# First raw-Bass version: banded window attention, batch-norm folding and a gathered 8-head product-key expert layer, all hand-synchronised

A Trainium2 kernel in raw Bass, reviewed for correctness before it was run.

## The reference

~~~python
import numpy as np
import jax
import jax.numpy as jnp
def _softmax(x, axis=-1):
    return jax.nn.softmax(x, axis=axis)
def _gelu(x):
    return jax.nn.gelu(x, approximate=True)
def _silu(x):
    return jax.nn.silu(x)
def _sigmoid(x):
    return jax.nn.sigmoid(x)
def _layernorm(x, axis=-1, eps=1e-05):
    m = jnp.mean(x, axis=axis, keepdims=True)
    v = jnp.var(x, axis=axis, keepdims=True)
    return (x - m) / jnp.sqrt(v + eps)
def _scatter_add(tgt, idx, src, axis=0):
    return tgt.at[idx].add(src)
def _segment_sum(src, seg, n):
    return jax.ops.segment_sum(src, seg, n)
kernel_name = 'mk_seq_preln_d1_jaxref_r4_1765f0'
def setup_inputs(seed: int=0):
    np.random.seed(seed)
    _w = jnp.asarray
    def _L0_attn_setup():
        import jax, jax.numpy as jnp
        import numpy as np
        H = 256
        W_CTX = 2
        def _local_attention(x, Wq, bq, Wk, bk, Wv, bv):
            B, S, Hd = x.shape
            Q = x @ Wq + bq
            K = x @ Wk + bk
            V = x @ Wv + bv
            w = W_CTX
            win = 2 * w + 1
            idx = jnp.arange(S)[:, None] + jnp.arange(-w, w + 1)[None, :]
            valid = (idx >= 0) & (idx < S)
            idx_c = jnp.clip(idx, 0, S - 1)
            Kw = K[:, idx_c]
            Vw = V[:, idx_c]
            scores = jnp.einsum('bsh,bswh->bsw', Q, Kw) / jnp.sqrt(jnp.float32(Hd))
            scores = jnp.where(valid[None], scores, -jnp.inf)
            probs = jax.nn.softmax(scores, axis=-1)
            return jnp.einsum('bsw,bswh->bsh', probs, Vw)
        key = jax.random.key(seed)
        ks = jax.random.split(key, 7)
        B, S = (4, 512)
        sd = 1.0 / np.sqrt(H)
        inp = {'sequence_output': jax.random.normal(ks[0], (B, S, H), dtype=jnp.float32), 'Wq': jax.random.uniform(ks[1], (H, H), jnp.float32, -sd, sd), 'bq': jax.random.uniform(ks[2], (H,), jnp.float32, -sd, sd), 'Wk': jax.random.uniform(ks[3], (H, H), jnp.float32, -sd, sd), 'bk': jax.random.uniform(ks[4], (H,), jnp.float32, -sd, sd), 'Wv': jax.random.uniform(ks[5], (H, H), jnp.float32, -sd, sd), 'bv': jax.random.uniform(ks[6], (H,), jnp.float32, -sd, sd)}
        return inp
    _L0_attn_in = _L0_attn_setup()
    def _L0_ffn_setup():
        import jax, jax.numpy as jnp
        import numpy as np
        B, S, H = (2, 256, 256)
        KD, NH, K = (128, 8, 8)
        NE = 16384
        NK = 64
        EPS = 1e-05
        key = jax.random.key(seed)
        ks = jax.random.split(key, 5)
        inputs = jax.random.normal(ks[0], (B, S, H), jnp.float32)
        bn_gamma = jnp.ones((H,), jnp.float32)
        bn_beta = jnp.zeros((H,), jnp.float32)
        w_q = jax.random.normal(ks[1], (2 * NH * KD, H), jnp.float32) * (1.0 / np.sqrt(H))
        keys_p = jax.random.normal(ks[2], (NH, NK, 2, KD), jnp.float32) * 0.02
        lim = float(np.sqrt(6.0 / (NE + H)))
        down = jax.random.uniform(ks[3], (NE, H), jnp.float32, -lim, lim)
        up = jax.random.uniform(ks[4], (NE, H), jnp.float32, -lim, lim)
        return {'inputs': inputs, 'bn_gamma': bn_gamma, 'bn_beta': bn_beta, 'w_q': w_q, 'keys_p': keys_p, 'down': down, 'up': up}
    _L0_ffn_in = _L0_ffn_setup()
    _d = {'L0_attn_sequence_output': _L0_attn_in['sequence_output'], 'L0_attn_Wq': _L0_attn_in['Wq'], 'L0_attn_bq': _L0_attn_in['bq'], 'L0_attn_Wk': _L0_attn_in['Wk'], 'L0_attn_bk': _L0_attn_in['bk'], 'L0_attn_Wv': _L0_attn_in['Wv'], 'L0_attn_bv': _L0_attn_in['bv'], 'L0_ffn_bn_gamma': _L0_ffn_in['bn_gamma'], 'L0_ffn_bn_beta': _L0_ffn_in['bn_beta'], 'L0_ffn_w_q': _L0_ffn_in['w_q'], 'L0_ffn_keys_p': _L0_ffn_in['keys_p'], 'L0_ffn_down': _L0_ffn_in['down'], 'L0_ffn_up': _L0_ffn_in['up']}
    _x0 = _d['L0_attn_sequence_output']
    _d['L0_attn_sequence_output'] = jax.random.normal(jax.random.fold_in(jax.random.key(seed), 1), (2, 4096, 256), dtype=_x0.dtype)
    del _x0
    return _d
def reference(L0_attn_sequence_output, L0_attn_Wq, L0_attn_bq, L0_attn_Wk, L0_attn_bk, L0_attn_Wv, L0_attn_bv, L0_ffn_bn_gamma, L0_ffn_bn_beta, L0_ffn_w_q, L0_ffn_keys_p, L0_ffn_down, L0_ffn_up):
    def _L0_attn_ref(sequence_output, Wq, bq, Wk, bk, Wv, bv):
        import jax, jax.numpy as jnp
        import numpy as np
        H = 256
        W_CTX = 2
        def _local_attention(x, Wq, bq, Wk, bk, Wv, bv):
            B, S, Hd = x.shape
            Q = x @ Wq + bq
            K = x @ Wk + bk
            V = x @ Wv + bv
            w = W_CTX
            win = 2 * w + 1
            idx = jnp.arange(S)[:, None] + jnp.arange(-w, w + 1)[None, :]
            valid = (idx >= 0) & (idx < S)
            idx_c = jnp.clip(idx, 0, S - 1)
            Kw = K[:, idx_c]
            Vw = V[:, idx_c]
            scores = jnp.einsum('bsh,bswh->bsw', Q, Kw) / jnp.sqrt(jnp.float32(Hd))
            scores = jnp.where(valid[None], scores, -jnp.inf)
            probs = jax.nn.softmax(scores, axis=-1)
            return jnp.einsum('bsw,bswh->bsh', probs, Vw)
        return _local_attention(sequence_output, Wq, bq, Wk, bk, Wv, bv)
    def _L0_ffn_ref(inputs, bn_gamma, bn_beta, w_q, keys_p, down, up):
        import jax, jax.numpy as jnp
        import numpy as np
        B, S, H = (2, 256, 256)
        KD, NH, K = (128, 8, 8)
        NE = 16384
        NK = 64
        EPS = 1e-05
        b, s, d = inputs.shape
        x = inputs.reshape(b * s, d)
        mean = x.mean(axis=0)
        var = x.var(axis=0)
        xn = (x - mean) * jax.lax.rsqrt(var + EPS) * bn_gamma + bn_beta
        xn = xn.reshape(b, s, d)
        q = (xn @ w_q.T).reshape(b, s, 2, NH, KD).transpose(2, 0, 1, 3, 4)
        sim = jnp.einsum('pbnhd,hkpd->pbnhk', q, keys_p)
        scores, idx = jax.lax.top_k(sim, K)
        all_scores = (scores[0][..., :, None] + scores[1][..., None, :]).reshape(b, s, NH, K * K)
        all_idx = (idx[0][..., :, None] * NK + idx[1][..., None, :]).reshape(b, s, NH, K * K)
        sc, pk = jax.lax.top_k(all_scores, K)
        indices = jnp.take_along_axis(all_idx, pk, axis=-1)
        wd = down[indices]
        hmid = jnp.einsum('bnd,bnhkd->bnhk', inputs, wd)
        hmid = jax.nn.sigmoid(sc) * jax.nn.gelu(hmid, approximate=False)
        wu = up[indices]
        return jnp.einsum('bnhk,bnhkd->bnd', hmid, wu)
    x = L0_attn_sequence_output
    x = x + _L0_attn_ref(_layernorm(x, axis=-1), L0_attn_Wq, L0_attn_bq, L0_attn_Wk, L0_attn_bk, L0_attn_Wv, L0_attn_bv)
    x = x + _L0_ffn_ref(_layernorm(x, axis=-1), L0_ffn_bn_gamma, L0_ffn_bn_beta, L0_ffn_w_q, L0_ffn_keys_p, L0_ffn_down, L0_ffn_up)
    return x
_drawn_inputs = setup_inputs
def setup_inputs(seed=0):
    import zlib
    import numpy as np
    out = dict(_drawn_inputs(seed))
    spreads = {'L0_ffn_bn_gamma': (1.0, 0.6), 'L0_ffn_bn_beta': (0.0, 0.8)}
    factors = {'L0_attn_bq': 8.0,
     'L0_attn_bk': 8.0,
     'L0_ffn_w_q': 8.0,
     'L0_ffn_keys_p': 8.0,
     'L0_ffn_down': 8.0,
     'L0_ffn_up': 8.0}
    for name, (base, spread) in spreads.items():
        noise = np.random.default_rng([zlib.crc32(name.encode()), seed]).standard_normal(out[name].shape)
        drawn = base * np.exp(spread * noise) if base else spread * noise
        out[name] = jnp.asarray(drawn.astype(out[name].dtype))
    for name, factor in factors.items():
        out[name] = (out[name] * factor).astype(out[name].dtype)
    return out
~~~

## The kernel

A first version; none has passed the check yet.

The kernel runs local attention over 33 overlapping 128-token windows and writes the residual and its layer norm to DRAM scratch, while GpSimd sums the batch-norm statistics. It folds the query projection and keys into one matrix, scales that by the batch norm, and takes a two-stage top 8 per head on VectorE. It then gathers joined down/up rows, forms the dot products against a copy of the token rows held in PSUM, and sums the weighted up rows on TensorE through diagonal matrices. Double buffers, per-slot DMA semaphores and loops over pairs of steps overlap the engines.

~~~python
import concourse.bass as bass
from concourse import mybir
from contextlib import ExitStack
def window_attention_peer_kernel(
    nc: bass.Bass,
    x: bass.AP,
    wq: bass.AP,
    bq: bass.AP,
    wk: bass.AP,
    bk: bass.AP,
    wv: bass.AP,
    bv: bass.AP,
    gamma: bass.AP,
    beta: bass.AP,
    w_query: bass.AP,
    keys_t: bass.AP,
    table: bass.AP,
    out: bass.AP,
):
    f32 = mybir.dt.float32
    u32 = mybir.dt.uint32
    ALU = mybir.AluOpType
    ACT = mybir.ActivationFunctionType
    AX = mybir.AxisListType
    P = 128
    NB, S, H = x.shape
    HC = H // P
    W = 2
    QS = P - 2 * W
    STEPS = (S - P) // QS + 1
    assert (STEPS - 1) * QS + P == S
    SCALE = float(H) ** -0.5
    EPS = 1e-5
    FAR = -1.0e30
    NH = 8
    K = 8
    NK = keys_t.shape[2]
    UNITS = 2 * NH
    TOKENS = NB * S
    TILES = TOKENS // P
    ctx = ExitStack()
    with ctx:
        def sb(name, shape, dt=f32):
            return ctx.enter_context(nc.sbuf_tensor(name, shape, dt))
        def sem(name):
            return ctx.enter_context(nc.semaphore(name))
        x_s = x.rearrange("b s d -> s b d")
        x2_d = nc.dram_tensor("x2_scratch", (NB, S, H), f32, kind="Internal").ap()
        ln2_d = nc.dram_tensor("ln2_scratch", (NB, S, H), f32, kind="Internal").ap()
        x2_s = x2_d.rearrange("b s d -> s b d")
        ln2_s = ln2_d.rearrange("b s d -> s b d")
        x2_t = x2_d.rearrange("b s d -> (b s) d")
        ln2_t = ln2_d.rearrange("b s d -> (b s) d")
        out_t = out.rearrange("b s d -> (b s) d")
        ident = sb("ident", [P, P])
        band = sb("band", [P, P])
        valid = sb("valid", [P, 3])
        iota8 = sb("iota8", [P, K])
        ones_row = sb("ones_row", [1, P])
        wq_sb = sb("wq_sb", [P, HC, H])
        wk_sb = sb("wk_sb", [P, HC, H])
        wv_sb = sb("wv_sb", [P, HC, H])
        bq_sb = sb("bq_sb", [P, HC])
        bk_sb = sb("bk_sb", [P, HC])
        bv_sb = sb("bv_sb", [P, H])
        gamma_sb = sb("gamma_sb", [P, HC])
        beta_sb = sb("beta_sb", [P, HC])
        fold = sb("fold", [P, HC, UNITS * NK])
        fold_n = sb("fold_n", [P, HC, UNITS * NK])
        fold_b = sb("fold_b", [1, UNITS * NK])
        rows = sb("rows", [P, NH, K, 2 * H])
        flat = rows[:, :, :, :].rearrange("p a b c -> p (a b c)")
        spot = [0]
        def shared(*dims):
            n = 1
            for d in dims:
                n *= d
            v = flat[:, spot[0]:spot[0] + n]
            spot[0] += n
            assert spot[0] <= NH * K * 2 * H
            names = "abcd"[:len(dims)]
            if len(dims) == 1:
                return v
            return v.rearrange(f"p ({' '.join(names)}) -> p {' '.join(names)}",
                               **{c: d for c, d in zip(names, dims)})
        wquery_sb = shared(UNITS, H)
        keys_sb = shared(UNITS, NK)
        xa = [shared(NB, H) for _ in range(2)]
        xr = [shared(NB, H) for _ in range(2)]
        ln = shared(NB, H)
        lnT = shared(HC, NB, P)
        qT = shared(HC, NB * P)
        kT = shared(HC, NB * P)
        v_sb = [shared(NB, H) for _ in range(2)]
        sm = shared(NB, P)
        pr = shared(NB, P)
        prT = shared(NB, P)
        x2 = [shared(NB, H) for _ in range(2)]
        ln2 = [shared(NB, H) for _ in range(2)]
        sq = shared(NB, H)
        acc = shared(3, 2, NB * H)
        bst = sb("bst", [P, 4, 6])
        mv = sb("mv", [P, 4, 2])
        veps = sb("veps", [P, 4])
        lnv = sb("lnv", [P, 4])
        y0 = sb("y0", [P, 4])
        y2 = sb("y2", [P, 4])
        y3 = sb("y3", [P, 4])
        y4 = sb("y4", [P, 4])
        rstd = sb("rstd", [P, 4])
        nmax = sb("nmax", [P, NB])
        rsum = [sb(f"rsum{i}", [P, NB]) for i in range(2)]
        rcp = sb("rcp", [P, NB])
        bs = sb("bs", [P, 12, HC])
        lnb = [sb(f"lnb{i}", [P, H]) for i in range(2)]
        xres = [sb(f"xres{i}", [P, H]) for i in range(2)]
        lnbT = sb("lnbT", [P, HC, P])
        top = sb("top", [P, UNITS, K])
        topi = sb("topi", [P, UNITS, K], u32)
        pair = sb("pair", [P, NH, K * K])
        best = sb("best", [P, NH, K])
        besti = sb("besti", [P, NH * K], u32)
        pos = sb("pos", [P, 2, NH * K], u32)
        hot = sb("hot", [P, 2, NH * K, K])
        hotv = sb("hotv", [P, 2, NH * K, K])
        part = sb("part", [P, 2, NH * K])
        idx = [sb(f"idx{i}", [P, NH * K], u32) for i in range(2)]
        sig = [sb(f"sig{i}", [P, NH * K]) for i in range(2)]
        hid = [sb(f"hid{i}", [P, NH * K]) for i in range(2)]
        erf = [sb(f"erf{i}", [P, NH * K]) for i in range(2)]
        gel = [sb(f"gel{i}", [P, NH * K]) for i in range(2)]
        coef = [sb(f"coef{i}", [P, NH * K]) for i in range(2)]
        diag = [sb(f"diag{i}", [P, K, P]) for i in range(2)]
        prod = sb("prod", [P, 4, H])
        outb = [sb(f"outb{i}", [P, H]) for i in range(2)]
        bank = [ctx.enter_context(nc.psum_tensor(f"bank{i}", [P, 512], f32)) for i in range(8)]
        ps_t = bank[0][:, :].rearrange("p (c b t) -> p c b t", c=HC, b=NB)
        ps_q = bank[1][:, :].rearrange("p (m t) -> p m t", m=HC)
        ps_k = bank[2][:, :].rearrange("p (m t) -> p m t", m=HC)
        ps_v = bank[3][:, :].rearrange("p (b d) -> p b d", b=NB)
        ps_s = bank[4][:, 0:NB * P].rearrange("p (b t) -> p b t", b=NB)
        ps_pt = bank[5][:, 0:NB * P].rearrange("p (b t) -> p b t", b=NB)
        ps_o = bank[6][:, :].rearrange("p (b d) -> p b d", b=NB)
        ps_f = bank[7]
        ps_st = bank[7][:, 0:4].rearrange("p (s c) -> p s c", s=2)
        ps_bt = bank[0][:, 0:HC * P].rearrange("p (c t) -> p c t", c=HC)
        ps_sim = [bank[1], bank[2]]
        ps_ln = [bank[3][:, i * H:(i + 1) * H] for i in range(2)]
        ps_y = [bank[4][:, 0:H], bank[5][:, 0:H]]
        weights_in = sem("weights_in")
        fold_in = sem("fold_in")
        xa_in = [sem(f"xa_in{i}") for i in range(2)]
        xr_in = [sem(f"xr_in{i}") for i in range(2)]
        x2_out = [sem(f"x2_out{i}") for i in range(2)]
        ln2_out = [sem(f"ln2_out{i}") for i in range(2)]
        lnb_in = [sem(f"lnb_in{i}") for i in range(2)]
        xres_in = [sem(f"xres_in{i}") for i in range(2)]
        rows_in = [sem(f"rows_in{h}") for h in range(NH)]
        out_done = [sem(f"out_done{i}") for i in range(2)]
        const_step = sem("const_step")
        const_ready = sem("const_ready")
        mv_set = sem("mv_set")
        bn_seen = sem("bn_seen")
        mv_ready = sem("mv_ready")
        veps_ready = sem("veps_ready")
        lnv_ready = sem("lnv_ready")
        seed_ready = sem("seed_ready")
        newton = sem("newton")
        rcp_ready = sem("rcp_ready")
        x2_ready = sem("x2_ready")
        ln_ready = sem("ln_ready")
        ln2_ready = sem("ln2_ready")
        v_ready = sem("v_ready")
        masked = sem("masked")
        nmax_ready = sem("nmax_ready")
        q_ready = sem("q_ready")
        k_ready = sem("k_ready")
        prT_ready = sem("prT_ready")
        lnT_ready = sem("lnT_ready")
        p_ready = sem("p_ready")
        t_done = sem("t_done")
        q_done = sem("q_done")
        k_done = sem("k_done")
        v_done = sem("v_done")
        pt_done = sem("pt_done")
        s_done = sem("s_done")
        o_done = sem("o_done")
        sq_ready = sem("sq_ready")
        stats_added = sem("stats_added")
        fold_done = sem("fold_done")
        fold_copied = sem("fold_copied")
        stat_done = sem("stat_done")
        bs_step = sem("bs_step")
        bs_veps = sem("bs_veps")
        bs_lnv = sem("bs_lnv")
        bs_seed = sem("bs_seed")
        shift_ready = sem("shift_ready")
        fold_n_ready = sem("fold_n_ready")
        shift_done = sem("shift_done")
        fold_b_ready = sem("fold_b_ready")
        bt_done = sem("bt_done")
        lnbT_ready = sem("lnbT_ready")
        psln_ready = sem("psln_ready")
        sim_done = sem("sim_done")
        top_ready = sem("top_ready")
        topi_ready = sem("topi_ready")
        pair_ready = sem("pair_ready")
        best_ready = sem("best_ready")
        besti_ready = sem("besti_ready")
        pos_ready = sem("pos_ready")
        hot_ready = sem("hot_ready")
        hotv_ready = sem("hotv_ready")
        part_ready = sem("part_ready")
        idx_ready = sem("idx_ready")
        sig_ready = sem("sig_ready")
        hid_ready = sem("hid_ready")
        erf_ready = sem("erf_ready")
        gel_ready = sem("gel_ready")
        coef_ready = sem("coef_ready")
        diag_ready = sem("diag_ready")
        rows_used = sem("rows_used")
        outb_ready = sem("outb_ready")
        block = ctx.enter_context(nc.Block())
        def known(i):
            return isinstance(i, int)
        def is_step(i):
            return not known(i) or 0 <= i < STEPS
        def is_tile(t):
            return not known(t) or 0 <= t < TILES
        def wait(eng, s, value):
            if not known(value) or value > 0:
                eng.wait_ge(s, value)
        def wait_apart(eng, s, value):
            if not known(value) or value > 0:
                eng.wait_ge(s, value)
                eng.nop(nofuse=True)
        def rounds(eng, first, last, body, regular_from, regular_to):
            for i in range(first, regular_from):
                body(i // 2, i % 2)
            with eng.Fori(regular_from // 2, (regular_to + 1) // 2) as half:
                body(half, 0)
                body(half, 1)
            for i in range(regular_to + 1, last + 1):
                body(i // 2, i % 2)
        A_FROM, A_TO = 4, 29
        B_FROM, B_TO = 4, 61
        @block.sync
        def _(sp):
            for dst, src in ((wq_sb, wq), (wk_sb, wk), (wv_sb, wv)):
                sp.dma_start(dst[:, :, :], src.rearrange("(c p) n -> p c n", p=P)).then_inc(weights_in, 16)
            sp.dma_start(bv_sb[:, :], bv.rearrange("(a n) -> a n", a=1).broadcast_to([P, H])).then_inc(weights_in, 16)
            for dst, src in ((bq_sb, bq), (bk_sb, bk), (gamma_sb, gamma), (beta_sb, beta)):
                sp.dma_start(dst[:, :], src.rearrange("(c p) -> p c", p=P),
                             allow_slow_non_contiguous=True).then_inc(weights_in, 16)
            def attention(half, par):
                i = 2 * half + par
                if is_step(i + 2):
                    wait(sp, ln_ready, i + 1)
                    sp.dma_start(xa[par], x_s[bass.ds(QS * (i + 2), P), :, :]).then_inc(xa_in[par], 16)
                if is_step(i - 1):
                    wait(sp, x2_ready, i - 2)
                    sp.dma_start(xr[1 - par], x_s[bass.ds(QS * (i - 1), P), :, :]).then_inc(xr_in[1 - par], 16)
                if is_step(i - 2):
                    n = i - 2
                    lo = 0 if known(n) and n == 0 else W
                    hi = P if known(n) and n == STEPS - 1 else P - W
                    wait(sp, x2_ready, n + 1)
                    sp.dma_start(x2_s[bass.ds(QS * n + lo, hi - lo), :, :], x2[par][lo:hi]).then_inc(x2_out[par], 16)
                    wait(sp, ln2_ready, n + 1)
                    sp.dma_start(ln2_s[bass.ds(QS * n + lo, hi - lo), :, :], ln2[par][lo:hi]).then_inc(ln2_out[par], 16)
            for i in (-2, -1):
                attention(i // 2, i % 2)
                if i == -2:
                    sp.dma_start(wquery_sb, w_query.rearrange("(u p) n -> p u n", p=P)).then_inc(fold_in, 16)
                    sp.dma_start(keys_sb, keys_t).then_inc(fold_in, 16)
            rounds(sp, 0, STEPS + 1, attention, A_FROM, A_TO)
            for par in range(2):
                n = (STEPS + 1 - par) // 2
                sp.wait_ge(x2_out[par], 16 * n)
                sp.wait_ge(ln2_out[par], 16 * n)
            def experts(half, par):
                t = 2 * half + par
                if is_tile(t + 1):
                    wait(sp, bt_done, t)
                    wait(sp, psln_ready, t)
                    sp.dma_start(lnb[1 - par][:, :], ln2_t[bass.ds(P * (t + 1), P), :]).then_inc(lnb_in[1 - par], 16)
                if is_tile(t):
                    wait(sp, outb_ready, t - 1)
                    sp.dma_start(xres[par][:, :], x2_t[bass.ds(P * t, P), :]).then_inc(xres_in[par], 16)
                if is_tile(t - 1):
                    wait(sp, outb_ready, t)
                    sp.dma_start(out_t[bass.ds(P * (t - 1), P), :], outb[1 - par][:, :]).then_inc(out_done[1 - par], 16)
            rounds(sp, -1, TILES, experts, B_FROM, B_TO)
            for par in range(2):
                sp.wait_ge(out_done[par], 16 * TILES // 2)
        @block.gpsimd
        def _(pool):
            g = nc.gpsimd
            g.memset(ident[:, :], 0.0).then_inc(const_step, 1)
            g.memset(band[:, :], 0.0).then_inc(const_step, 1)
            g.memset(valid[:, :], 1.0).then_inc(const_step, 1)
            g.memset(ones_row[:, :], 1.0).then_inc(const_step, 1)
            g.iota(iota8[:, :], [[1, K]], base=0, channel_multiplier=0,
                   allow_small_or_imprecise_dtypes=True).then_inc(const_step, 1)
            pool.wait_ge(const_step, 5)
            g.affine_select(out=ident[:, :], in_=ident[:, :], compare_op=ALU.not_equal, fill=1.0,
                            base=0, pattern=[[-1, P]], channel_multiplier=1).then_inc(const_step, 1)
            g.affine_select(out=band[:, :], in_=band[:, :], compare_op=ALU.is_ge, fill=FAR,
                            base=W, pattern=[[-1, P]], channel_multiplier=1).then_inc(const_step, 1)
            g.affine_select(out=valid[:, 0:2], in_=valid[:, 0:2], compare_op=ALU.is_ge, fill=0.0,
                            base=P - W - 1, pattern=[[0, 2]], channel_multiplier=-1).then_inc(const_step, 1)
            pool.wait_ge(const_step, 8)
            g.affine_select(out=band[:, :], in_=band[:, :], compare_op=ALU.is_ge, fill=FAR,
                            base=W, pattern=[[1, P]], channel_multiplier=-1).then_inc(const_step, 1)
            g.affine_select(out=valid[:, 1:3], in_=valid[:, 1:3], compare_op=ALU.is_ge, fill=0.0,
                            base=-W, pattern=[[0, 2]], channel_multiplier=1).then_inc(const_step, 1)
            pool.wait_ge(const_step, 10)
            g.memset(rcp[:, :], 1.0).then_inc(const_ready, 1)
            def batch_sums(half, par):
                n = 2 * half + par
                kind = 0 if known(n) and n == 0 else 2 if known(n) and n == STEPS - 1 else 1
                first = kind != 1 or (known(n) and n == 1)
                l2 = ln2[par].rearrange("p b d -> p (b d)")
                wait(pool, ln2_ready, n + 1)
                if first:
                    g.tensor_copy(acc[:, kind, 0, :], l2).then_inc(stats_added, 1)
                    g.tensor_tensor(acc[:, kind, 1, :], l2, l2, ALU.mult).then_inc(stats_added, 1)
                else:
                    wait(pool, stats_added, 2 * n)
                    g.tensor_tensor(sq.rearrange("p b d -> p (b d)"), l2, l2, ALU.mult).then_inc(sq_ready, 1)
                    g.tensor_tensor(acc[:, kind, 0, :], acc[:, kind, 0, :], l2, ALU.add).then_inc(stats_added, 1)
                    wait(pool, sq_ready, n - 1)
                    g.tensor_tensor(acc[:, kind, 1, :], acc[:, kind, 1, :],
                                    sq.rearrange("p b d -> p (b d)"), ALU.add).then_inc(stats_added, 1)
            rounds(pool, 0, STEPS - 1, batch_sums, 4, 31)
            def gather(half, par):
                t = 2 * half + par
                wait_apart(pool, idx_ready, t + 1)
                for h in range(NH):
                    wait_apart(pool, rows_used, NH * (t - 1) + h + 1)
                    for k in range(K):
                        g.indirect_dma_start(
                            out=rows[:, h, k, :], out_offset=None, in_=table,
                            in_offset=bass.IndirectOffsetOnAxis(ap=idx[par][:, K * h + k:K * h + k + 1], axis=0),
                        ).then_inc(rows_in[h], 16)
            rounds(pool, 0, TILES - 1, gather, 4, 63)
        @block.tensor
        def _(pe):
            mm = nc.tensor.matmul
            pe.wait_ge(const_ready, 1)
            pe.wait_ge(fold_in, 32)
            for n in range(4):
                c, u0 = n // 2, NH * (n % 2)
                pe.wait_ge(fold_copied, n) if n else None
                for u in range(u0, u0 + NH):
                    last = mm(ps_f[:, (u - u0) * NK:(u - u0 + 1) * NK], wquery_sb[:, u, c * P:(c + 1) * P],
                              keys_sb[:, u, :], start=True, stop=True)
                last.then_inc(fold_done, 1)
            pe.wait_ge(weights_in, 16 * 8)
            def transposes(n):
                wait(pe, ln_ready, n + 1)
                for c in range(HC):
                    for b in range(NB):
                        last = nc.tensor.transpose(ps_t[:, c, b, :], ln[:, b, c * P:(c + 1) * P], ident[:, :])
                last.then_inc(t_done, 1)
            def attention(half, par):
                i = 2 * half + par
                if is_step(i):
                    wait(pe, lnT_ready, i + 1)
                    for ps, w, freed, done in ((ps_q, wq_sb, q_ready, q_done), (ps_k, wk_sb, k_ready, k_done)):
                        wait(pe, freed, i)
                        for m in range(HC):
                            for c in range(HC):
                                last = mm(ps[:, m, :], w[:, c, m * P:(m + 1) * P],
                                          lnT[:, c, :, :].rearrange("p b t -> p (b t)"),
                                          start=(c == 0), stop=(c == HC - 1))
                        last.then_inc(done, 1)
                    wait(pe, v_ready, i)
                    for b in range(NB):
                        for c in range(HC):
                            last = mm(ps_v[:, b, :], lnT[:, c, b, :], wv_sb[:, c, :], start=(c == 0), stop=(c == HC - 1))
                    last.then_inc(v_done, 1)
                if is_step(i - 1):
                    wait(pe, prT_ready, i - 1)
                    wait(pe, p_ready, i)
                    for b in range(NB):
                        last = nc.tensor.transpose(ps_pt[:, b, :], pr[:, b, :], ident[:, :])
                    last.then_inc(pt_done, 1)
                if is_step(i + 1):
                    transposes(i + 1)
                if is_step(i):
                    wait(pe, q_ready, i + 1)
                    wait(pe, k_ready, i + 1)
                    for b in range(NB):
                        for c in range(HC):
                            last = mm(ps_s[:, b, :], qT[:, c, b * P:(b + 1) * P], kT[:, c, b * P:(b + 1) * P],
                                      start=(c == 0), stop=(c == HC - 1))
                    last.then_inc(s_done, 1)
                if is_step(i - 1):
                    wait(pe, prT_ready, i)
                    wait(pe, v_ready, i)
                    wait(pe, x2_ready, i - 1)
                    for b in range(NB):
                        last = mm(ps_o[:, b, :], prT[:, b, :], v_sb[1 - par][:, b, :], start=True, stop=True)
                    last.then_inc(o_done, 1)
            rounds(pe, -1, STEPS, attention, 4, 31)
            pe.wait_ge(stats_added, 2 * STEPS)
            pe.wait_ge(fold_copied, 4)
            for s in range(2):
                for c in range(HC):
                    parts = [(kind, b) for kind in range(3) for b in range(NB)]
                    for n, (kind, b) in enumerate(parts):
                        lo = b * H + c * P
                        last = mm(ps_st[:, s, c:c + 1], acc[:, kind, s, lo:lo + P], valid[:, kind:kind + 1],
                                  start=(n == 0), stop=(n == len(parts) - 1))
            last.then_inc(stat_done, 1)
            pe.wait_ge(shift_ready, 1)
            for n in range(2):
                for c in range(HC):
                    last = mm(ps_sim[n][0:1, :], bs[:, 10, c:c + 1], fold[:, c, n * 512:(n + 1) * 512],
                              start=(c == 0), stop=(c == HC - 1))
            last.then_inc(shift_done, 1)
            pe.wait_ge(fold_b_ready, 1)
            pe.wait_ge(fold_n_ready, 1)
            def add_experts(t, par, h):
                wait(pe, diag_ready, NH * t + h + 1)
                for k in range(K):
                    last = mm(ps_y[par], diag[h % 2][:, k, :], rows[:, h, k, H:2 * H],
                              start=(h == 0 and k == 0), stop=(h == NH - 1 and k == K - 1))
                last.then_inc(rows_used, 1)
            def experts(half, par):
                t = 2 * half + par
                if is_tile(t + 1):
                    wait(pe, lnbT_ready, t + 1)
                    wait(pe, lnb_in[1 - par], 16 * (half + 1 + par))
                    for c in range(HC):
                        last = nc.tensor.transpose(ps_bt[:, c, :], lnb[1 - par][:, c * P:(c + 1) * P], ident[:, :])
                    last.then_inc(bt_done, 1)
                if is_tile(t - 1):
                    add_experts(t - 1, 1 - par, NH - 1)
                if is_tile(t + 1):
                    wait(pe, lnbT_ready, t + 2)
                    wait(pe, topi_ready, UNITS * (t + 1))
                    for n in range(2):
                        cols = slice(n * 512, (n + 1) * 512)
                        for c in range(HC):
                            mm(ps_sim[n][:, :], lnbT[:, c, :], fold_n[:, c, cols], start=(c == 0), stop=False)
                        last = mm(ps_sim[n][:, :], ones_row[:, :], fold_b[:, cols], start=False, stop=True)
                    last.then_inc(sim_done, 1)
                if is_tile(t):
                    wait(pe, outb_ready, t - 1)
                    for h in range(NH - 1):
                        add_experts(t, par, h)
            rounds(pe, -1, TILES, experts, B_FROM, B_TO)
        @block.scalar
        def _(act):
            a = nc.scalar.activation
            act.wait_ge(weights_in, 16 * 8)
            for n in range(4):
                c, u0 = n // 2, NH * (n % 2)
                act.wait_ge(fold_done, n + 1)
                a(fold[:, c, u0 * NK:(u0 + NH) * NK], ps_f[:, :], ACT.Copy).then_inc(fold_copied, 1)
            def attention(half, par):
                i = 2 * half + par
                if is_step(i):
                    wait(act, q_done, i + 1)
                    for m in range(HC):
                        last = a(qT[:, m, :], ps_q[:, m, :], ACT.Identity, bias=bq_sb[:, m:m + 1])
                    last.then_inc(q_ready, 1)
                wait(act, veps_ready, i + 2)
                a(lnv[:, :], veps[:, :], ACT.Ln).then_inc(lnv_ready, 1)
                wait(act, lnv_ready, i + 2)
                a(y0[:, :], lnv[:, :], ACT.Exp, scale=-0.5).then_inc(seed_ready, 1)
                if is_step(i):
                    wait(act, k_done, i + 1)
                    for m in range(HC):
                        last = a(kT[:, m, :], ps_k[:, m, :], ACT.Identity, bias=bk_sb[:, m:m + 1])
                    last.then_inc(k_ready, 1)
                if is_step(i - 1):
                    wait(act, pt_done, i)
                    a(prT, ps_pt, ACT.Copy).then_inc(prT_ready, 1)
                if is_step(i + 1):
                    wait(act, t_done, i + 2)
                    a(lnT, ps_t, ACT.Copy).then_inc(lnT_ready, 1)
                if is_step(i):
                    wait(act, nmax_ready, i + 1)
                    for b in range(NB):
                        last = a(pr[:, b, :], sm[:, b, :], ACT.Exp, bias=nmax[:, b:b + 1],
                                 accum_out=rsum[par][:, b:b + 1])
                    last.then_inc(p_ready, 1)
            rounds(act, -1, STEPS + 1, attention, 4, 31)
            act.wait_ge(bs_veps, 1)
            a(bs[:, 4, :], bs[:, 3, :], ACT.Ln).then_inc(bs_lnv, 1)
            act.wait_ge(bs_lnv, 1)
            a(bs[:, 5, :], bs[:, 4, :], ACT.Exp, scale=-0.5).then_inc(bs_seed, 1)
            act.wait_ge(shift_done, 1)
            for n in range(2):
                last = a(fold_b[:, n * 512:(n + 1) * 512], ps_sim[n][0:1, :], ACT.Copy)
            last.then_inc(fold_b_ready, 1)
            def spread(t, par, h):
                wait(act, rows_used, NH * t + h - 1)
                wait(act, coef_ready, NH * t + h + 1)
                for k in range(K):
                    last = a(diag[h % 2][:, k, :], ident[:, :], ACT.Copy, scale=coef[par][:, K * h + k:K * h + k + 1])
                last.then_inc(diag_ready, 1)
            def experts(half, par):
                t = 2 * half + par
                if is_tile(t + 1):
                    wait(act, bt_done, t + 2)
                    a(lnbT[:, :, :], ps_bt, ACT.Copy).then_inc(lnbT_ready, 1)
                    wait(act, hid_ready, NH * t)
                    wait(act, lnb_in[1 - par], 16 * (half + 1 + par))
                    a(ps_ln[1 - par], lnb[1 - par][:, :], ACT.Copy).then_inc(psln_ready, 1)
                if is_tile(t - 1):
                    spread(t - 1, 1 - par, NH - 1)
                if is_tile(t):
                    for h in range(NH):
                        wait(act, hid_ready, NH * t + h + 1)
                        cols = slice(K * h, K * (h + 1))
                        a(erf[par][:, cols], hid[par][:, cols], ACT.Erf, scale=0.5 ** 0.5).then_inc(erf_ready, 1)
                        if h:
                            spread(t, par, h - 1)
                        if h == 4 and is_tile(t + 1):
                            wait(act, best_ready, NH * (t + 2))
                            a(sig[1 - par][:, :], best[:, :, :].rearrange("p h k -> p (h k)"),
                              ACT.Sigmoid).then_inc(sig_ready, 1)
                elif is_tile(t + 1):
                    wait(act, best_ready, NH * (t + 2))
                    a(sig[1 - par][:, :], best[:, :, :].rearrange("p h k -> p (h k)"),
                      ACT.Sigmoid).then_inc(sig_ready, 1)
            rounds(act, -1, TILES, experts, B_FROM, B_TO)
        @block.vector
        def _(dve):
            v = nc.vector
            v.memset(mv[:, :, :], 1.0).then_inc(mv_set, 1)
            dve.wait_ge(mv_set, 1)
            dve.wait_ge(const_ready, 1)
            dve.wait_ge(weights_in, 16 * 8)
            def refine(var, y, a1, a2, a3, res, count, base):
                v.tensor_tensor(a1, y, y, ALU.mult).then_inc(count, 1)
                wait(dve, count, base + 1)
                v.tensor_tensor(a2, a1, var, ALU.mult).then_inc(count, 1)
                wait(dve, count, base + 2)
                v.tensor_scalar(a3, a2, -0.5, 1.5, ALU.mult, ALU.add).then_inc(count, 1)
                wait(dve, count, base + 3)
                v.tensor_tensor(res, y, a3, ALU.mult).then_inc(count, 1)
                wait_apart(dve, count, base + 4)
            def attention(half, par):
                i = 2 * half + par
                ahead, behind = is_step(i + 1), is_step(i - 2)
                if behind:
                    n = i - 2
                    wait(dve, p_ready, n + 1)
                    v.reciprocal(rcp[:, :], rsum[par][:, :]).then_inc(rcp_ready, 1)
                if ahead:
                    wait(dve, xa_in[1 - par], 16 * (half + 1 + par))
                    for b in range(NB):
                        last = v.bn_stats(bst[:, b, :], xa[1 - par][:, b, :])
                if behind:
                    wait(dve, rcp_ready, n + 1)
                    wait(dve, o_done, n + 1)
                    wait(dve, xr_in[par], 16 * half)
                    wait(dve, x2_out[par], 16 * (half - 1))
                    for b in range(NB):
                        last = v.scalar_tensor_tensor(x2[par][:, b, :], ps_o[:, b, :], rcp[:, b:b + 1],
                                                      xr[par][:, b, :], ALU.mult, ALU.add)
                    last.then_inc(x2_ready, 1)
                    wait(dve, x2_ready, n + 1)
                    for b in range(NB):
                        last = v.bn_stats(bst[:, NB + b, :], x2[par][:, b, :])
                lo, hi = 0 if ahead else NB, 2 * NB if behind else NB
                if ahead or behind:
                    last.then_inc(bn_seen, 1)
                    wait_apart(dve, bn_seen, i + 2)
                    for b in range(lo, hi):
                        last = v.bn_aggr(mv[:, b, :], bst[:, b, :])
                    last.then_inc(mv_ready, 1)
                else:
                    v.memset(y2[:, :], 1.0).then_inc(bn_seen, 1)
                    v.memset(y3[:, :], 1.0).then_inc(mv_ready, 1)
                wait(dve, mv_ready, i + 2)
                v.tensor_scalar(veps[:, :], mv[:, :, 1], EPS, None, ALU.add).then_inc(veps_ready, 1)
                if is_step(i):
                    wait(dve, v_done, i + 1)
                    wait(dve, o_done, i - 1)
                    v.tensor_tensor(v_sb[par], ps_v, bv_sb[:, :].unsqueeze(1).broadcast_to([P, NB, H]),
                                    ALU.add).then_inc(v_ready, 1)
                wait(dve, seed_ready, i + 2)
                refine(veps[:, :], y0[:, :], y2[:, :], y3[:, :], y4[:, :], rstd[:, :], newton, 4 * (i + 1))
                if ahead:
                    wait(dve, t_done, i + 1)
                    for b in range(NB):
                        last = v.tensor_scalar(ln[:, b, :], xa[1 - par][:, b, :], mv[:, b, 0:1], rstd[:, b:b + 1],
                                               ALU.subtract, ALU.mult)
                    last.then_inc(ln_ready, 1)
                if behind:
                    wait(dve, ln2_out[par], 16 * (half - 1))
                    wait(dve, stats_added, 2 * (n - 1))
                    for b in range(NB):
                        last = v.tensor_scalar(ln2[par][:, b, :], x2[par][:, b, :], mv[:, NB + b, 0:1],
                                               rstd[:, NB + b:NB + b + 1], ALU.subtract, ALU.mult)
                    last.then_inc(ln2_ready, 1)
                if is_step(i):
                    wait(dve, s_done, i + 1)
                    v.scalar_tensor_tensor(sm, ps_s, SCALE, band[:, :].unsqueeze(1).broadcast_to([P, NB, P]),
                                           ALU.mult, ALU.add).then_inc(masked, 1)
                    wait(dve, masked, i + 1)
                    v.tensor_reduce(nmax[:, :], sm, AX.X, ALU.max, negate=True).then_inc(nmax_ready, 1)
            rounds(dve, -1, STEPS + 1, attention, 4, 31)
            count = [0]
            def then(ins):
                count[0] += 1
                ins.then_inc(bs_step, 1)
                dve.wait_ge(bs_step, count[0])
            dve.wait_ge(stat_done, 1)
            mean, ex2, msq, var_e, _, seed, a1, a2, a3, inv, shift, fac = (bs[:, n, :] for n in range(12))
            then(v.tensor_scalar(mean, ps_st[:, 0, :], 1.0 / TOKENS, None, ALU.mult))
            then(v.tensor_scalar(ex2, ps_st[:, 1, :], 1.0 / TOKENS, EPS, ALU.mult, ALU.add))
            then(v.tensor_tensor(msq, mean, mean, ALU.mult))
            v.tensor_tensor(var_e, ex2, msq, ALU.subtract).then_inc(bs_veps, 1)
            dve.wait_ge(bs_seed, 1)
            then(v.tensor_tensor(a1, seed, seed, ALU.mult))
            then(v.tensor_tensor(a2, a1, var_e, ALU.mult))
            then(v.tensor_scalar(a3, a2, -0.5, 1.5, ALU.mult, ALU.add))
            then(v.tensor_tensor(inv, seed, a3, ALU.mult))
            then(v.tensor_tensor(fac, inv, gamma_sb[:, :], ALU.mult))
            then(v.tensor_tensor(a1, mean, fac, ALU.mult))
            v.tensor_tensor(shift, beta_sb[:, :], a1, ALU.subtract).then_inc(shift_ready, 1)
            for c in range(HC):
                last = v.tensor_scalar(fold_n[:, c, :], fold[:, c, :], fac[:, c:c + 1], None, ALU.mult)
            last.then_inc(fold_n_ready, 1)
            def dots(t, half, par, h):
                if h == 0:
                    wait(dve, psln_ready, t + 1)
                wait(dve, rows_in[h], 16 * K * (t + 1))
                for k in range(K):
                    last = v.tensor_tensor_reduce(
                        out=prod[:, k % 4, :], in0=rows[:, h, k, 0:H], in1=ps_ln[par], scale=1.0, scalar=0.0,
                        op0=ALU.mult, op1=ALU.add, accum_out=hid[par][:, K * h + k:K * h + k + 1])
                last.then_inc(hid_ready, 1)
            def gate(t, par, h):
                cols = slice(K * h, K * (h + 1))
                n = NH * t + h + 1
                wait(dve, erf_ready, n)
                if h == 0:
                    wait(dve, sig_ready, t + 1)
                v.scalar_tensor_tensor(gel[par][:, cols], erf[par][:, cols], 1.0, hid[par][:, cols],
                                       ALU.add, ALU.mult).then_inc(gel_ready, 1)
                wait(dve, gel_ready, n)
                v.scalar_tensor_tensor(coef[par][:, cols], gel[par][:, cols], 0.5, sig[par][:, cols],
                                       ALU.mult, ALU.mult).then_inc(coef_ready, 1)
            def best_keys(n, p):
                if p == 0:
                    wait_apart(dve, sim_done, n + 1)
                for u in range(p * NH, (p + 1) * NH):
                    v.max(top[:, u, :], ps_sim[p][:, (u - p * NH) * NK:(u - p * NH + 1) * NK]).then_inc(top_ready, 1)
                wait_apart(dve, top_ready, UNITS * n + (p + 1) * NH)
                for u in range(p * NH, (p + 1) * NH):
                    v.max_index(topi[:, u, :], top[:, u, :],
                                ps_sim[p][:, (u - p * NH) * NK:(u - p * NH + 1) * NK]).then_inc(topi_ready, 1)
                if p == 1:
                    first = top[:, 0:NH, :].unsqueeze(3).broadcast_to([P, NH, K, K])
                    second = top[:, NH:UNITS, :].unsqueeze(2).broadcast_to([P, NH, K, K])
                    v.tensor_tensor(pair[:, :, :].rearrange("p h (i j) -> p h i j", i=K), first, second,
                                    ALU.add).then_inc(pair_ready, 1)
            def best_pairs(n):
                wait(dve, sig_ready, n)
                wait_apart(dve, pair_ready, n + 1)
                for h in range(NH):
                    v.max(best[:, h, :], pair[:, h, :]).then_inc(best_ready, 1)
                wait_apart(dve, best_ready, NH * (n + 1))
                for h in range(NH):
                    last = v.max_index(besti[:, K * h:K * (h + 1)], best[:, h, :], pair[:, h, :])
                last.then_inc(besti_ready, 1)
            def name_rows(n, par):
                wait(dve, besti_ready, n + 1)
                v.tensor_scalar(pos[:, 0, :], besti[:, :], 3, None, ALU.logical_shift_right).then_inc(pos_ready, 1)
                v.tensor_scalar(pos[:, 1, :], besti[:, :], K - 1, None, ALU.bitwise_and).then_inc(pos_ready, 1)
                wait(dve, pos_ready, 2 * (n + 1))
                v.tensor_tensor(hot[:, :, :, :].rearrange("p s n k -> p (s n) k"),
                                pos[:, :, :].rearrange("p s n -> p (s n)").unsqueeze(2).broadcast_to([P, 2 * NH * K, K]),
                                iota8[:, :].unsqueeze(1).broadcast_to([P, 2 * NH * K, K]),
                                ALU.is_equal).then_inc(hot_ready, 1)
                wait(dve, hot_ready, n + 1)
                wait(dve, topi_ready, UNITS * (n + 1))
                for s in range(2):
                    v.tensor_tensor(hotv[:, s, :, :].rearrange("p (h k) m -> p h k m", h=NH),
                                    hot[:, s, :, :].rearrange("p (h k) m -> p h k m", h=NH),
                                    topi[:, s * NH:(s + 1) * NH, :].unsqueeze(2).broadcast_to([P, NH, K, K]),
                                    ALU.mult).then_inc(hotv_ready, 1)
                wait(dve, hotv_ready, 2 * (n + 1))
                v.tensor_reduce(part[:, :, :], hotv[:, :, :, :], AX.X, ALU.add).then_inc(part_ready, 1)
                wait(dve, part_ready, n + 1)
                v.scalar_tensor_tensor(idx[par][:, :], part[:, 0, :], float(NK), part[:, 1, :],
                                       ALU.mult, ALU.add).then_inc(idx_ready, 1)
            def finish(t, half, par):
                wait(dve, rows_used, NH * (t + 1))
                wait(dve, xres_in[par], 16 * (half + 1))
                wait(dve, out_done[par], 16 * half)
                v.tensor_tensor(outb[par][:, :], ps_y[par], xres[par][:, :], ALU.add).then_inc(outb_ready, 1)
            def experts(half, par):
                t = 2 * half + par
                for h in range(NH):
                    if is_tile(t):
                        dots(t, half, par, h)
                    if h == 0 and is_tile(t - 1):
                        gate(t - 1, 1 - par, NH - 1)
                    if h > 0 and is_tile(t):
                        gate(t, par, h - 1)
                    if is_tile(t + 1):
                        if h in (0, 1):
                            best_keys(t + 1, h)
                        if h == 2:
                            best_pairs(t + 1)
                        if h == 3:
                            name_rows(t + 1, 1 - par)
                    if h == 4 and is_tile(t - 1):
                        finish(t - 1, half if par else half - 1, 1 - par)
            rounds(dve, -1, TILES, experts, B_FROM, B_TO)
def kernel(L0_attn_sequence_output, L0_attn_Wq, L0_attn_bq, L0_attn_Wk, L0_attn_bk, L0_attn_Wv, L0_attn_bv,
           L0_ffn_bn_gamma, L0_ffn_bn_beta, L0_ffn_w_q, L0_ffn_keys_p, L0_ffn_down, L0_ffn_up):
    import numpy as np
    import concourse.bacc as bacc
    from concourse.bass_utils import run_bass_kernel_spmd
    keys = np.asarray(L0_ffn_keys_p)
    nh, nk, halves, kd = keys.shape
    arrays = {
        "x": L0_attn_sequence_output, "wq": L0_attn_Wq, "bq": L0_attn_bq, "wk": L0_attn_Wk, "bk": L0_attn_bk,
        "wv": L0_attn_Wv, "bv": L0_attn_bv, "gamma": L0_ffn_bn_gamma, "beta": L0_ffn_bn_beta,
        "w_query": L0_ffn_w_q,
        "keys_t": keys.transpose(3, 2, 0, 1).reshape(kd, halves * nh, nk),
        "table": np.concatenate([np.asarray(L0_ffn_down), np.asarray(L0_ffn_up)], axis=1),
    }
    arrays = {n: np.ascontiguousarray(a) for n, a in arrays.items()}
    nc = bacc.Bacc("TRN2", target_bir_lowering=False, num_devices=1)
    args = [nc.dram_tensor(n, a.shape, mybir.dt.from_np(a.dtype), kind="ExternalInput").ap()
            for n, a in arrays.items()]
    shape = arrays["x"].shape
    out = nc.dram_tensor("out", shape, mybir.dt.float32, kind="ExternalOutput").ap()
    window_attention_peer_kernel(nc, *args, out)
    r = run_bass_kernel_spmd(nc, [arrays], core_ids=[0])
    return r.results[0]["out"]
~~~

## The check

The check is the build for the chip, then a run in the instruction-level simulator with its race detector on. The run must end, and the outputs must be finite and agree with the reference within bounds. The ways it can end:

A. it passes
B. a data race: two accesses to the same memory (SBUF, PSUM or DRAM) that nothing orders, a PSUM bank conflict among them
C. a semaphore race: a wait that different increments can meet, or an increment or clear that is not ordered with a wait and can change what the wait sees
D. deadlock or hang: instructions wait on each other for ever, whether the build finds the cycle, the simulator stops, or the run times out
E. NaN or inf turns up in an output or on the way
F. wrong values: finite, but they differ from the reference by more than the check allows
G. a read of memory that was never written or still holds another tile's data, or an access out of bounds
H. the build refuses the kernel: no space, an operand or instruction that the hardware rules do not allow, or a check of the builder such as low-precision accumulation
I. the chip stops the program with an error

## The review, before the run

**Space and shapes.** `rows` takes 128 KiB per partition, and all SBUF tensors come to about 191 KiB, under the usable 208 KiB. The `shared` views use 16640 of 32768 floats. Windows: 32·124 + 128 = 4096, and the stored rows tile the sequence exactly. The layouts of `keys_t`, `w_query` and `fold` agree on u = half·8 + head. `idx` stays at or below 4095.

**Loops.** `rounds` gives SP steps 0..34 after -2 and -1, and ACT and DVE -1..34. PE gets -1..33 and Pool 0..32. The special windows n = 0, 1 and 32 fall outside the symbolic ranges. Tiles run -1..64 on SP, PE, ACT and DVE, and 0..63 on Pool.

**DMA counts.** `weights_in` gets 8 DMAs and is awaited at 128; `fold_in` gets 2 and is awaited at 32. `xa_in`, `xr_in`, `x2_out`, `ln2_out`, `lnb_in`, `xres_in` and `out_done` have one transfer in flight per slot. For example, `16 * (half + 1 + par)` is 16 at t = -1 and 32 at t = 1. `rows_in[h]` gets 128 per tile. The next batch waits on `rows_used`, which follows the dot products that consumed the last batch.

**Attention buffers.** `ln` is guarded by `t_done`, and `lnT` by PE order before `t_done`. `ps_q`/`ps_k` are guarded by `q_ready`/`k_ready`, `v_sb` by `o_done`, and `ps_o` by `x2_ready`. `ps_s` has no direct wait on `masked`, but PE waits for `p_ready`, which follows `nmax_ready`. `rsum[par]` is read before the `nmax_ready` that allows its rewrite. Same-engine read-after-write has waits throughout (`bn_seen`, `mv_ready`, `newton`, `masked`).

**Reuse of `rows`.** The first gather waits for `idx_ready`. That follows `stat_done`, `stats_added` 66 and SP's waits for both scratch stores, so every aliased buffer is dead.

**Progress.** `gate(t-1, 7)` precedes `best_keys(t+1, 0)`. It releases `spread`, `add_experts(t-1, 7)` and then the next `sim_done`. No cycle found.

**Uninitialised data.** `mv` is preset to 1.0, so the unused statistics stay finite. `acc` is fully written and masked by `valid`.

**Numerics.** The Newton step, `E[x²] − mean²` on normalised rows, and the exact gelu match the reference. A near tie may flip an expert for a token or two out of 65536 token-heads. That is a small risk.

**PSUM banks in the expert phase.** `ps_bt`, `ps_sim` and `ps_y` have separate banks and ordered reuse. The exception is `ps_ln = [bank[3][:, i * H:(i + 1) * H] for i in range(2)]`: both slots sit in bank 3, over all four quadrants.

In iteration t, ACT writes tile t+1 with `a(ps_ln[1 - par], lnb[1 - par][:, :], ACT.Copy)`. It first waits for `hid_ready` at 8t, meaning only that tile t-1's dot products ended. DVE in the same iteration runs `dots(t, half, par, 0)`, reading `in1=ps_ln[par]`. It waits for `psln_ready` at t+1, which is the previous copy, and for `rows_in[0]`.

Neither wait orders this copy against these reads. For t ≥ 1, ACT's copy precedes `spread(t-1, 7)`. DVE's `dots(t, 0)` precedes the `gate(t-1, 7)` that spread needs. `dots(t, 1)` onward is ordered through `sim_done`. The eight reductions of head 0 are not, and at t = 0 head 1 is exposed too.

The bytes differ, 256 columns each, but the Trainium skill's PSUM page reports collisions for ScalarE against VectorE at disjoint columns of one bank and quadrant. The slot semaphores protect data reuse, not the bank. Timing may overlap: the copy waits for `add_experts(t-1, 6)` and a transpose, while rows for (t, 0) arrive a few microseconds after (t-1, 7). Banks 6 and 7 are idle here.

Least trusted place: bank 3 shared by the two `ps_ln` slots. If the detector compares bytes only, this goes unseen and the rest looks sound.

Chances: A 0.31, B 0.50, C 0.02, D 0.03, E 0.01, F 0.04, G 0.02, H 0.06, I 0.01.

Forecast: B

## The result

The version failed with a data race.

~~~text
PsumBankConflict: PSUM bank conflict (core 0): DVE READ(bank3) and the earlier Activation WRITE(bank3) both use PSUM bank 3, partitions 0-31, and nothing orders them: the earlier instruction is Activation instruction #349 and engine DVE is only synchronized with Activation instructions through #346. Two engines may not access one 2048-byte PSUM bank within the same 32-partition quadrant at the same time, reads included and whether or not their bytes overlap (here partitions 0-127 on Activation and 0-127 on DVE): the bank is one single-ported RAM per partition and the hardware does not arbitrate. On trn2 the NEFF runs to completion and NRT reports TRAINIUM_NC_ERROR_TYPE_PSUM_COLLISION (NRT_EXEC_COMPLETED_WITH_ERR, code 1004), a colliding read can return corrupted data and a colliding Activation or DVE write is mostly dropped; measured for every pairing of a PE write, an Activation read or write and a DVE read or write in one block, clean across quadrants and across banks. Order the two with a semaphore wait, or put them on different banks. (neuron-cc's scheduler fences such pairs, in a pass concourse does not run; Tile serializes the accesses to each PSUM bank.)
Prior Instruction I-2904 : ACT Activation wait:S[lnb_in1]>=16 out=[dt.float32@bank3_set+256:[[512, 128], [1, 256]]] in=[dt.float32@lnb1_set:[[256, 128], [1, 256]], 0, 1, 0] func=ActivationFunctionType.Copy  update:S[psln_ready]++1
Current Instruction I-4308 : DVE TENSOR_TENSOR_REDUCE wait:S[rows_in0]>=128 out=[dt.float32@prod_set:[[1024, 128], [1, 256]], dt.float32@hid0_set:[[64, 128], [1, 1]]] in=[dt.float32@rows_set:[[32768, 128], [1, 256]], dt.float32@bank3_set:[[512, 128], [1, 256]], 0, 1] isa_opcode=174 verify=True op_name=TENSOR_TENSOR_REDUCE rd1_en=True subdim=0 shape=CustomDveShape.TTSS imm2=0.0 row=1 perf_max=0 stateful=False 
~~~

## The repair

A later version passed the same check. Against the failing version:

~~~diff
--- before.py
+++ after.py
@@ -131,7 +131,6 @@
         gel = [sb(f"gel{i}", [P, NH * K]) for i in range(2)]
         coef = [sb(f"coef{i}", [P, NH * K]) for i in range(2)]
         diag = [sb(f"diag{i}", [P, K, P]) for i in range(2)]
-        prod = sb("prod", [P, 4, H])
         outb = [sb(f"outb{i}", [P, H]) for i in range(2)]
         bank = [ctx.enter_context(nc.psum_tensor(f"bank{i}", [P, 512], f32)) for i in range(8)]
         ps_t = bank[0][:, :].rearrange("p (c b t) -> p c b t", c=HC, b=NB)
@@ -145,7 +144,7 @@
         ps_st = bank[7][:, 0:4].rearrange("p (s c) -> p s c", s=2)
         ps_bt = bank[0][:, 0:HC * P].rearrange("p (c t) -> p c t", c=HC)
         ps_sim = [bank[1], bank[2]]
-        ps_ln = [bank[3][:, i * H:(i + 1) * H] for i in range(2)]
+        ps_ln = [bank[3][:, 0:H], bank[6][:, 0:H]]
         ps_y = [bank[4][:, 0:H], bank[5][:, 0:H]]
         weights_in = sem("weights_in")
         fold_in = sem("fold_in")
@@ -635,7 +634,7 @@
                 wait(dve, rows_in[h], 16 * K * (t + 1))
                 for k in range(K):
                     last = v.tensor_tensor_reduce(
-                        out=prod[:, k % 4, :], in0=rows[:, h, k, 0:H], in1=ps_ln[par], scale=1.0, scalar=0.0,
+                        out=rows[:, h, k, 0:H], in0=rows[:, h, k, 0:H], in1=ps_ln[par], scale=1.0, scalar=0.0,
                         op0=ALU.mult, op1=ALU.add, accum_out=hid[par][:, K * h + k:K * h + k + 1])
                 last.then_inc(hid_ready, 1)
             def gate(t, par, h):
~~~

## Which parts matter

Each of these was run through the same check:

- only the part of the repair at lines 148 to 148 (from `ps_ln = [bank[3][:, i * H:(i + 1) * H] for i in range(2)]`) of the failing version: failed with a data race ("RaceCondition: Single-core race (core 0) / WRITE(prod) without proper synchronization with prior op WRITE(prod) which is DVE instruction #845, but this WRITE is only synchronized with DVE instructions through #844. / Prior Instruction I-4308 : DVE TENSOR_TENSOR_REDUCE wait:S[rows_in0]>=128 out=[dt.float32@prod_set:[[1024, 128], [1, 256]], dt.float32@hid0_set:[[64, 128], [1, 1]]] in=[dt.float32@rows_set:[[32768, 128], [1, 256]], dt.float32@bank3_set:[[512, 128], [1, 256]], 0, 1] isa_opcode=174 verify=True op_name=TENSOR_TENSOR_REDUCE rd1_en=True subdim=0 ")
- only the part of the repair at lines 638 to 638 (from `out=prod[:, k % 4, :], in0=rows[:, h, k, 0:H], in1=ps_ln[par], scale=1`) of the failing version: failed with a data race, as before
- the repair without its part at lines 134 to 134 (from `prod = sb("prod", [P, 4, H])`) of the failing version: passed the check
- the repair without its part at lines 148 to 148 (from `ps_ln = [bank[3][:, i * H:(i + 1) * H] for i in range(2)]`) of the failing version: failed with a data race, as before

## Why

The fault is the placement `ps_ln = [bank[3][:, i * H:(i + 1) * H] for i in range(2)]`. It puts both slots of a double buffer into one PSUM bank, over all 128 partitions. The semaphores protect each slot's data. Nothing keeps ScalarE off the bank while VectorE reads the other slot for head 0.

The message's waits identify the trip. The Activation instruction waits for `S[lnb_in1]>=16` and writes `bank3_set+256`, which is `ps_ln[1]`. The code waits for `16 * (half + 1 + par)` on `lnb_in[1 - par]`, so par is 0 and half is 0. This is the copy in trip t = 0, which prepares tile 1.

The VectorE instruction waits for `S[rows_in0]>=128`. Since `16 * K * (t + 1)` is 128 at t = 0, this is the first reduction of `dots` for tile 0, head 0, reading `ps_ln[0]`.

In trip 0, ScalarE waits for `bt_done` to reach 2 and for `lnb_in[1]`. `wait(act, hid_ready, NH * t)` has the value 0 and is skipped. VectorE waits for `psln_ready` to reach 1, which the copy of trip -1 gives, and for the gathered rows. Neither this copy nor this reduction waits for the other.

The instruction numbers fit. From the copy of trip -1 onward, ScalarE runs that copy, the sigmoid, then the `lnbT` copy and the `ps_ln` copy of trip 0. If the first is #346, the last is #349, and VectorE is reported as synchronized only through #346.

In later trips, `hid_ready` at 8t orders the copy behind tile t-1's reductions only. On VectorE, the reductions of `dots(t, 0)` still come before any wait that something after the copy satisfies.

The new line, `ps_ln = [bank[3][:, 0:H], bank[6][:, 0:H]]`, gives each parity its own bank. The copy for tile t+1 then no longer shares a bank with the reductions of tile t; it does share one with those of tile t-1, and `hid_ready` orders those. Bank 6 was `ps_o`, whose attention use is over by then. This cures the conflict.

The bank line alone does not pass. That run stops on `WRITE(prod)` against an earlier `WRITE(prod)`, the earlier one being the same I-4308. K is 8 and `prod[:, k % 4, :]` has four slots, so k = 4 overwrites the slot of k = 0 with no semaphore between them. The printed message is cut before the second instruction; k = 4 of the same head is what the code points to.

The new `out=rows[:, h, k, 0:H]` gives every reduction of a tile its own destination, the down row it has just read. Of a gathered row, TensorE reads only `H:2 * H`. The next gather waits for `rows_used`, which follows `hid_ready` through `erf`, `coef` and `diag`.

This second change removes an unordered overwrite of a scratch tensor that nothing reads. No output value depended on it.

Both changes are needed. The output change alone, and the repair without the bank line, fail as before. Deleting the `prod` declaration has nothing to do with the fault: the repair without that deletion passed. A `prod` with eight slots, or a semaphore between its reuses, was not run.

## On a chip

The bank conflict can do harm: the Trainium skill's PSUM page reports that a ScalarE access and a VectorE access overlapping on one bank and quadrant raise the collision error, even at disjoint columns; colliding reads mostly get wrong data, while a write that collided only with a read, the pairing here, landed intact. Whether the two overlap in time in this kernel is not shown. The unordered `prod` writes should change no result, since the code never reads `prod`.

## The review in hindsight

The review named the right line and letter. The deciding step was to ask what orders the copy of tile t+1 against the reductions of tile t, instead of stopping at slot reuse: "Neither wait orders this copy against these reads." It then applied the rule by bank and quadrant, so the disjoint 256-column halves did not count as safe. Its remark that head 1 is exposed too at t = 0 also holds: of that trip's two copies, `sim_done` follows the `lnbT` copy and not the `ps_ln` copy.

It missed the second race. "Same-engine read-after-write has waits throughout" covers reads after writes and says nothing of a write after a write. `prod` is not mentioned at all. Setting `K = 8` beside `out=prod[:, k % 4, :]` would have shown slots reused within one head with no increment between them. So "the rest looks sound" was too generous, as the run of the bank line alone shows.

## What to carry to other kernels

When a double buffer lives in PSUM, put its slots in different banks, or order the engines by bank and quadrant, in both cases besides the waits for each slot's reuse; disjoint columns do not separate them. Ask for each write ahead whether anything orders it against the reads of the other slot. Check rotating scratch outputs for writes after writes on one engine, by setting the slot count against the loop count, even where nothing reads them. After one race is fixed, expect that it may have hidden another.
